# Multi-head grid attention with spatial bias, output projection, residual and layer normalisation

A Trainium2 kernel in raw Bass, and a series of changes to it. Each change is traced through the code, then its result is given.

The kernel works through 16 images of 900 tokens, each as 60 units of two grid rows for one of four head pairs, with scores issued six units ahead. TensorE fills `s_ps` with scores, `pv_ps` with context and two `r_ps` banks with projections, value tiles and output tiles. ScalarE takes exponentials and evicts projections; the vector engine adds the bias, transposes and sums output tiles; gpsimd combines the softmax of the two key halves, splits operands into high and low parts and finds the reciprocal deviation; DMAs move inputs, weights and results. Each engine runs its own program, and explicit semaphores order them: `bank_full` and `bank_free` count the uses of each `r_ps` bank, and counters such as `exp_done`, `weight_done`, `ctx_kept` and `x_lo` guard the shared SBUF slots.

## The inputs

The reference program's inputs, by name, type and shape:

~~~text
x: float32 [16, 30, 30, 512]
L0_conv_wq: float32 [512, 512]
L0_conv_bq: float32 [512]
L0_conv_wk: float32 [512, 512]
L0_conv_bk: float32 [512]
L0_conv_wv: float32 [512, 512]
L0_conv_bv: float32 [512]
L0_conv_wo: float32 [512, 512]
L0_conv_bo: float32 [512]
L0_conv_ln_gamma: float32 [512]
L0_conv_ln_beta: float32 [512]
L0_conv_spatial_bias: float32 [59, 59]
~~~

## The kernel

This version passes the check below. Parts that the changes do not touch are left out, as marked.

~~~python
from contextlib import ExitStack
import concourse.bass as bass
from concourse import mybir
F32 = mybir.dt.float32
F32R = mybir.dt.float32r
ALU = mybir.AluOpType
ACT = mybir.ActivationFunctionType
B, GRID, D, HEADS = 16, 30, 512, 8
S = GRID * GRID
DK = D // HEADS
TT = 128
FULL = S // TT
REST = S - FULL * TT
REST_ROWS = REST * B
NT = FULL + 1
HALF = S // 2
QUAD = 32
BLOCKS = -(-HALF // QUAD)
SK = BLOCKS * QUAD
KT = D // 128
PAIRS = HEADS // 2
PER_PAIR = GRID // 2
UNITS = PAIRS * PER_PAIR
PER_GROUP = 5
PAIR_GROUPS = -(-PER_PAIR // PER_GROUP)
GROUPS = PAIRS * PAIR_GROUPS
BIAS = 2 * GRID - 1
WIN = HALF // GRID + 2 * (PER_PAIR - 1)
EPS = 1e-5
BIG = 3.0e38
CLAMP = 80.0
PARTS = 3
TERMS = [(0, 0), (0, 1), (1, 0)]
KEY, QUERY = 0, 1
PIECES = [(KEY, 0), (KEY, 1), (QUERY, 0), (QUERY, 1)]
AHEAD = 6
RING = 7
STATS = 4
SLOTS = 4
END = UNITS + 10
PV_UNITS = [6, 10, 16, 20, 26, 30, 36, 40, 46, 50, 56, 60]
SPLIT_UNITS = [0, 0, 3, 5, 9, 13, 15]
REST_UNIT = 3
LOAD_X = [19, 21, 25, 28, 31, 33, 35, 37]
X_UNITS = [26, 28, 30, 33, 35, 37, 39, 41]
STAGE_SLOT = [0, 1, 2, 3, 0, 1, 0]
STAGES = 4
LOADS = {5: (1, 0), 7: (1, 1), 9: (1, 2), 11: (1, 3), 21: (2, 0), 23: (2, 1), 25: (2, 2), 27: (2, 3),
         35: (3, 0), 37: (3, 1), 39: (3, 2), 41: (3, 3), 56: (4, 0), 57: (4, 1), 58: (4, 2), 59: (4, 3)}
FINAL_UNITS = [54, 54, 58, 58, 62, 62, 64, 64]
FINAL_EVICT = [57, 57, 61, 61, 64, 65, 66, 67]
def pv_groups(u):
    return [g for g, at in enumerate(PV_UNITS) if at == u]
def pieces(p, js=range(4)):
    return [("piece", p, j) for j in js]
def value(t):
    return ("value", t)
def out(t):
    return ("out", t)
GAPS = {2: [out(0)] + pieces(1, (3,)), 4: [out(1)], 8: [out(2)] + pieces(2, (0,)), 12: [out(3)] + pieces(2, (1,)),
        14: [out(4)] + pieces(2, (2,)), 18: [out(5)] + pieces(2, (3,)), 22: [out(6)] + pieces(3, (0,)), 24: pieces(3, (2, 1)),
        28: pieces(3, (3,)), 32: [value(0), value(1)], 34: [value(2)], 38: [value(3), value(4)], 42: [value(5), value(6)],
        44: pieces(4, (0,)), 48: pieces(4, (1, 2)), 52: pieces(4, (3,)) + pieces(5, (0,)), 54: pieces(5, (1,)),
        58: pieces(5, (2,))}
SEQUENCE = [item for u in sorted(GAPS) for item in GAPS[u]]
EVICT = {item: u + (2 if n and item[0] != "out" else 1) for u in GAPS for n, item in enumerate(GAPS[u])}
XB = 128
X_BLOCKS = XB // QUAD
X_TILES = -(-S // XB)
BANK = {item: n % 2 for n, item in enumerate(SEQUENCE)}
PROLOGUE = [("first_xt", t) for t in range(NT)] + pieces(4) + [value(t) for t in range(NT)] + pieces(5, (0, 1, 2)) + [("bv_wo", 0)]
PROLOGUE_STEPS = {-6: [value(0), value(1), value(2)], -4: [value(3), value(4), value(5)],
                  -2: [value(6), value(7)] + pieces(5, (0, 1, 2)) + [("bv_wo", 0)]}
def bank_of(item):
    if item[0] in ("first_xt", "final"):
        return item[1] % 2
    if item[0] == "bv_wo":
        return 0
    if item == value(FULL):
        return 1 - BANK[value(FULL - 1)]
    return BANK[item]
def wanted(item, first, last):
# ... lines 83 to 87 left out
def background(u, first, last):
    work = [item for item in GAPS.get(u, []) if wanted(item, first, last)]
    if last:
        work += [("final", t) for t in range(NT) if FINAL_UNITS[t] == u]
    return work
def order(first, last):
    return [w for u in range(END) for w in background(u, first, last)]
# ... lines 95 to 99 left out
def out_tiles(u, first, last):
    return [w for w in evicted(u, first, last) if w[0] in ("out", "final")]
def in_bank(items, bank):
    return [w for w in items if bank_of(w) == bank]
BANKS = 2
COUNTS = [[len(in_bank(PROLOGUE, bank)), len(in_bank(order(True, False), bank)),
           len(in_bank(order(False, False), bank))] for bank in range(BANKS)]
class Image:
    def __init__(self, b, first=False, last=False):
        self.b, self.first, self.last = b, first, last
        self.units = END if last else UNITS
        self.order = order(first, last)
    def start(self, bank):
        before, in_first, in_middle = COUNTS[bank]
        return before + (0 if self.first else (self.b - 1) * in_middle + in_first)
    def use(self, item):
        bank = bank_of(item)
        return self.start(bank) + in_bank(self.order, bank).index(item)
    def unit(self, u):
        return self.b * UNITS + u
    def pair(self, p):
        return self.b * PAIRS + p
    def group(self, g):
        return self.b * GROUPS + g
    def live(self, u):
        return not (self.first and u < 0) and not (self.last and u >= UNITS)
    def groups(self, u):
        before = [] if self.first else [(Before(self), g) for g in pv_groups(u + UNITS)]
        return before + [(self, g) for g in pv_groups(u) if u < UNITS or self.last]
    def background(self, u):
        return background(u, self.first, self.last)
    def evicted(self, u):
        return evicted(u, self.first, self.last) if u >= 0 else []
    def out_tiles(self, u):
        return [w for w in out_tiles(u, self.first, self.last) if w[0] == "out"] if u >= 0 else []
    def finals(self, u):
        return [w for w in out_tiles(u, self.first, self.last) if w[0] == "final"] if u >= 0 else []
class Prologue:
    b, first, last = -1, True, False
    def use(self, item):
        return in_bank(PROLOGUE, bank_of(item)).index(item)
    def pair(self, p):
        return p - PAIRS
def images(eng, body):
    im = Image(0, first=True)
    for u in range(-AHEAD, UNITS):
        body(im, u)
    for b in range(1, B - 1):
        im = Image(b)
        for u in range(UNITS):
            body(im, u)
    im = Image(B - 1, last=True)
    for u in range(END):
        body(im, u)
def known(n, least=0):
    return isinstance(n, int) and n <= least
def rows(t):
    return REST_ROWS if t == FULL else TT
def group_of_tile(t):
    return (TT * t + TT - 1) // (2 * GRID) // PER_GROUP
def tiles_to(gi):
    return min(FULL, -(-(gi + 1) * PER_GROUP * 2 * GRID // TT))
def x_rows(t):
    return min(XB, S - XB * t)
def x_tiles_to(token):
    return -(-token // XB)
# ... lines 166 to 170 left out
def x_slot(t):
    return (t + SLOTS - 1) % SLOTS
def slot_uses(i):
    return len([t for t in range(FULL) if t % SLOTS == i])
def group_units(g):
    return min(PER_GROUP, PER_PAIR - g % PAIR_GROUPS * PER_GROUP)
def attention_layernorm(nc, x, wq, bq, wk, bk, wv, bv, wo, bo, gamma, beta, spatial_bias, out):
    x_t = x.rearrange("b h w d -> b (h w) d")
    out_t = out.rearrange("b h w d -> b (h w) d")
    with ExitStack() as ctx:
        def sb(name, shape, dt=F32):
            return ctx.enter_context(nc.sbuf_tensor(name, shape, dt))
        def sem(name):
            return ctx.enter_context(nc.semaphore(name))
        def dram(name, shape, dt):
            return nc.dram_tensor(name, shape, dt, kind="Internal").ap()
# ... lines 187 to 194 left out
        with nc.sbuf_tensor("last_tokens", [TT, NT, D], F32) as last_tokens:
# ... lines 196 to 204 left out
        with nc.sbuf_tensor("x_turned", [128, 2, D], F32) as x_turned:
# ... lines 206 to 238 left out
        def weight_view(flat_ap, at):
            return flat_ap[:, at:at + KT * D].rearrange("p (k n) -> p k n", k=KT)
# ... lines 241 to 247 left out
        s_ps = ctx.enter_context(nc.psum_tensor("s_ps", [128, 2, 2, 512], F32))
        pv_ps = ctx.enter_context(nc.psum_tensor("pv_ps", [128, 2, 512], F32))
        r_ps = ctx.enter_context(nc.psum_tensor("r_ps", [128, BANKS, 512], F32))
# ... lines 251 to 327 left out
        def y_of(t, final):
            return last_tokens[0:rows(t), t, :] if final else y[0:rows(t), t % SLOTS, :]
        def staged(im, t):
            n = rows(t)
            return turned_flat[0:n, t * D:t * D + D] if im is pro else (
                stage[0:n, STAGE_SLOT[t], :] if STAGE_SLOT[t] < 2 else stage_too[0:n, STAGE_SLOT[t] - 2, :])
        def context_of(t):
            if t == FULL:
                return ctx_rest[:, :, :, :].rearrange("p a i b -> p a (i b)")
            return ctx_sb[:, :, t * TT:t * TT + TT]
        def kept_to(i, tile):
            return sum(16 * len(value_parts(t)) for t in range(tile) if STAGE_SLOT[t] == i)
        def kept_in(i, images):
            return kept_to(i, FULL) * images
        def out_no(im, work):
            return FULL * (im.b if work[0] == "final" else im.b - 1) + work[1]
        def columns(half):
            return slice(half * HALF, (half + 1) * HALF)
        @block.sync
        def _(sp):
            def by_rows(w):
                return w.rearrange("(t p) n -> p t n", p=128)
# ... lines 350 to 363 left out
            for a in range(2):
                for r in range(2):
                    row, r0 = 2 * QUAD * a + QUAD * r, 3 + HALF // GRID * r - a
                    lines = bass.AP(tensor=bias_grid.tensor, offset=bias_grid.offset + r0 * BIAS,
                                    ap=[[1, GRID], [1, (WIN - 1) * BIAS + GRID]])
                    sp.dma_start(chunk[row:row + GRID, 0:(WIN - 1) * BIAS + GRID], lines).then_inc(chunk_in, 16)
            sp.wait_ge(pad_cleared, 1)
            for b in range(2):
                for r in range(2):
                    sp.dma_start(v_dram[b, r, HALF:SK, :], stage[0:SK - HALF, 0, :]).then_inc(v_padded, 16)
            def keep_split(kind, first, rest, src, kept):
                sp.wait_ge(lo_done[first], 1)
                for part in range(2):
                    sp.dma_start(w_split[0, :, kind, part, :, :], w_sb[:, kind, part, :, :].bitcast(F32)).then_inc(kept, 16)
                sp.wait_ge(lo_done[rest], 1)
                for p in range(1, PAIRS):
                    for part in range(2):
                        sp.dma_start(w_split[p, :, kind, part, :, :],
                                     src[:, part, :, 128 * p - 128:128 * p].bitcast(F32)).then_inc(kept, 16)
            keep_split(KEY, "wk0", "wk", wk_split, wk_kept)
            sp.dma_start(raw_wo, by_rows(wo)).then_inc(wo_raw, 16)
            def keep_value(im, t):
                sp.wait_ge(v_staged, FULL * (im.b + 1) + t + 1 + (im is not pro))
                if im.b > 0:
                    for i in range(2):
                        sp.wait_ge(v_in[i], 64 * PAIRS // 2 * im.b)
                if t == FULL:
                    sp.dma_start(v_rest.rearrange("i b d -> (i b) d"), staged(im, t)).then_inc(v_rest_kept, 16)
                else:
                    for half, j, r, n in value_parts(t):
                        sp.dma_start(v_dram[(im.b + 1) % 2, half, j:j + n, :], staged(im, t)[r:r + n, :]
                                     ).then_inc(v_kept[STAGE_SLOT[t]], 16)
            def rest_values(b):
                sp.wait_ge(v_rest_kept, 16)
                sp.dma_start(v_dram[b % 2, 1, HALF - REST:HALF, :], v_rest[:, b, :]).then_inc(v_rest_in, 16)
            def load_x(b, t, a):
                n = x_rows(t)
                blocks, m = -(-n // QUAD), min(QUAD, n)
                part = bass.AP(tensor=x.tensor, offset=x.offset + (b * S + XB * t) * D + QUAD * a,
                               ap=[[D, m], [128, KT], [QUAD * D, blocks], [1, QUAD]])
                sp.dma_start(x_nat[QUAD * a:QUAD * a + m, x_slot(t), 0:KT * blocks * QUAD].rearrange(
                    "p (k b c) -> p k b c", k=KT, b=blocks), part).then_inc(x_in[x_slot(t)], 16)
            def load_residual(b, t):
                sp.dma_start(y[:, t % SLOTS, :], x_t[b, t * TT:t * TT + TT, :]
                             ).then_inc(res_in[t % SLOTS], 16)
            def store(im, work):
# ... lines 410 to 416 left out
                else:
                    sp.dma_start(out_t[b, t * TT:t * TT + TT, :], y_of(t, final)).then_inc(stored[t % SLOTS], 16)
            def body(im, u):
                for work in im.evicted(u):
# ... lines 421 to 443 left out
                if not im.last:
                    for t in range(X_TILES):
                        if u == LOAD_X[t] and t >= SLOTS:
                            sp.wait_ge(x_turn, X_TILES * im.b + t - SLOTS + 1)
                        elif u == LOAD_X[t] and im.first:
                            use = ("first_xt", x_slot(t))
                            sp.wait_ge(bank_full[bank_of(use)], pro.use(use) + 1)
                        elif u == LOAD_X[t]:
                            sp.wait_ge(stored[x_slot(t)], 16 * slot_uses(x_slot(t)) * im.b)
# ... lines 453 to 470 left out
        def _(pe):
            def bank_wait(im, use):
                bank, n = bank_of(use), im.use(use)
                if not known(n):
                    pe.wait_ge(bank_free[bank], n)
            def first_xt(t):
                use = ("first_xt", t)
                bank, tile, n = bank_of(use), first_x(t), rows(t)
                bank_wait(pro, use)
                pe.wait_ge(first_x_in[t], 16 * REST if t == FULL else 16)
                for k in range(KT):
                    last = pe.transpose(r_ps[:, bank, k * TT:k * TT + n], tile[0:n, 128 * k:128 * k + 128], ident[0:n, 0:n])
                last.then_inc(bank_full[bank], 1)
            def first_xt_ready(t):
                use = ("first_xt", t)
                pe.wait_ge(bank_free[bank_of(use)], pro.use(use) + 1)
            def piece(im, p, j):
                kind, half = PIECES[j]
                use = ("piece", p, j)
                bank, pair = bank_of(use), im.pair(p)
                bank_wait(im, use)
                if im is pro and j == 0:
                    first_xt_ready(NT - 2)
                    first_xt_ready(NT - 1)
                if p == PAIRS and im is not pro:
                    pe.wait_ge(x_lo, X_TILES * im.b + x_tiles_to(HALF * (half + 1)))
                if half == 0:
                    if known(pair):
                        pe.wait_ge(lo_done[("wk0", "wq0")[kind]], 1)
                    else:
                        pe.wait_ge(w_in[kind], 16 * pair)
                for k in range(KT):
                    for i, (a, c) in enumerate(TERMS):
# ... lines 504 to 506 left out
            def value_tile(im, t):
                bank = bank_of(("value", t))
                n, at = rows(t), TT * t
                bank_wait(im, ("value", t))
                if im is not pro:
                    pe.wait_ge(x_lo, X_TILES * im.b + x_tiles_to(at + TT))
                elif t == 0:
                    pe.wait_ge(lo_done["wv"], 1)
                for k in range(KT):
                    for i, (a, c) in enumerate(TERMS):
# ... lines 517 to 519 left out
            def bv_through_wo(im):
                use = ("bv_wo", 0)
                bank = bank_of(use)
                bank_wait(im, use)
                pe.wait_ge(bv_widened, KT)
                pe.wait_ge(wo_raw, 16)
                for k in range(KT):
                    last = pe.matmul(r_ps[0:TT, bank, :], bv_wide[:, k, :], raw_wo[:, k, :], start=(k == 0), stop=(k == KT - 1))
                last.then_inc(bank_full[bank], 1)
            def out_tile(im, work):
                t = work[1]
                bank = bank_of(work)
                bank_wait(im, work)
                if work[0] == "final":
                    pe.wait_ge(final_lo, t + 1)
                else:
                    pe.wait_ge(split_lo, out_no(im, work) + 1)
                for k in range(KT):
                    for i, (a, c) in enumerate(TERMS):
                        last = pe.matmul(r_ps[0:rows(t), bank, :], ctx_split[:, t % 2, a, k, 0:rows(t)], wo_sb[:, c, k, :],
                                         start=(k == 0 and i == 0), stop=(k == PAIRS - 1 and i == PARTS - 1))
                last.then_inc(bank_full[bank], 1)
            def work_on(im, work):
                if work[0] == "first_xt":
                    first_xt(work[1])
                elif work[0] == "piece":
                    piece(im, work[1], work[2])
                elif work[0] == "value":
                    value_tile(im, work[1])
                elif work[0] == "bv_wo":
                    bv_through_wo(im)
                else:
                    out_tile(im, work)
            def scores(im, u):
                p, v = divmod(u, PER_PAIR)
                unit = im.unit(u)
                if v == 0:
                    of = pro if im.first and u == 0 else im
                    for bank in range(BANKS):
                        mine = pieces(PAIRS if of is pro else p, (3,) if p == 1 else range(4))
                        mine = [of.use(use) + 1 for use in mine if bank_of(use) == bank]
                        if mine:
                            pe.wait_ge(bank_free[bank], max(mine))
                        elif p == 1:
                            pe.wait_ge(bank_free[bank], im.start(bank))
                if not known(unit, 1):
                    pe.wait_ge(scores_min, 2 * (unit - 1))
                for a in range(2):
                    q0 = GRID * (2 * v + a)
                    for r in range(2):
                        row = 2 * QUAD * a + QUAD * r
                        for head in range(2):
                            d = slice(DK * head, DK * head + DK)
                            last = pe.matmul(s_ps[row:row + QUAD, u % 2, head, 0:HALF], q_sb[d, p % 2, q0:q0 + QUAD],
                                             k_sb[d, p % 2, columns(r)], start=True, stop=True, skip_group_check=True)
                last.then_inc(scores_full, 1)
            def context(im, g):
                p, gi = divmod(g, PAIR_GROUPS)
                n, group = group_units(g), im.group(g)
                pe.wait_ge(turned, im.unit(PER_PAIR * p + PER_GROUP * gi + n))
                if gi == 0:
                    pe.wait_ge(v_in[p % 2], 64 * (PAIRS // 2 * im.b + p // 2 + 1))
                if not known(group):
                    pe.wait_ge(ctx_kept, group)
                for j in range(BLOCKS):
                    for a in range(2):
                        half = slice(2 * QUAD * a, 2 * QUAD * a + 2 * QUAD)
                        for head in range(2):
                            d = slice(DK * head, DK * head + DK)
                            last = pe.matmul(pv_ps[d, a, 0:n * GRID].rearrange("d (u w) -> d u w", u=n),
                                             values[half, p % 2, j, d],
                                             prob_t[half, g % 2, 0:n, head, QUAD * j:QUAD * j + GRID],
                                             start=(j == 0), stop=(j == BLOCKS - 1), skip_group_check=True)
                last.then_inc(pv_full, 1)
            pe.wait_ge(ident_ok, 1)
            for t in range(NT):
                work_on(pro, ("first_xt", t))
            for work in pieces(4):
                work_on(pro, work)
            pe.wait_ge(q_cleared, 1)
            def body(im, u):
                if u % 2 == 0:
                    for x in (u + AHEAD, u + AHEAD + 1):
                        if im.live(x):
                            scores(im, x)
                if u < 0:
                    for work in PROLOGUE_STEPS.get(u, []):
                        work_on(pro, work)
                    return
                for of, g in im.groups(u):
                    context(of, g)
                for work in im.background(u):
                    work_on(im, work)
            images(pe, body)
        @block.scalar
        def _(act):
            def weight_hi(name, dst, src, scale=1.0):
                nc.scalar.activation(dst, src, ACT.Copy, scale=scale).then_inc(hi_done[name], 1)
            def by_rows(w):
                return w.rearrange("(t p) n -> p t n", p=128)
            def next_weights(kind, p):
                act.dma_start(w_sb[:, kind, :, :, :].bitcast(F32), w_split[(p + 1) % PAIRS, :, kind]
                              ).then_inc(w_in[kind], 16)
            def first_hi_of(t):
                m, bank = rows(t), bank_of(("first_xt", t))
                act.wait_ge(bank_full[bank], pro.use(("first_xt", t)) + 1)
                turned_x = r_ps[:, bank, 0:KT * TT].rearrange("p (k t) -> p k t", k=KT)[:, :, 0:m]
                if t == FULL:
                    nc.scalar.activation(xt[:, 0, :, FULL * TT:S], turned_x[:, :, 0:m:B], ACT.Copy)
                    nc.scalar.activation(rest_xt[:, 0, :, :], turned_x, ACT.Copy).then_inc(first_hi, 1)
                else:
                    nc.scalar.activation(xt[:, 0, :, t * TT:t * TT + m], turned_x, ACT.Copy).then_inc(first_hi, 1)
            def keep_piece(im, p, j):
                kind, half = PIECES[j]
# ... lines 634 to 643 left out
            def stage_value(im, t):
# ... lines 645 to 658 left out
                act.wait_ge(bank_full[bank], im.use(use) + 1)
                nc.scalar.activation(staged(im, t), r_ps[0:n, bank, :], ACT.Copy).then_inc(bank_free[bank], 1)
                act.wait_ge(bank_free[bank], im.use(use) + 1)
                act.nop(nofuse=True).then_inc(v_staged, 1)
# ... lines 663 to 685 left out
            def ratios(im, x):
                s = im.unit(x) // 2 % STATS
                act.wait_ge(lead_bound, im.unit(x) // 2 + 1)
                nc.scalar.activation(ratio[:, s, :], lead[:, s, :], ACT.Exp).then_inc(ratio_done, 1)
# ... lines 690 to 710 left out
            def final_split(im, t):
                m = rows(t)
                if t == FULL:
                    act.wait_ge(ctx_rest_kept, B)
                else:
                    act.wait_ge(ctx_kept, GROUPS * im.b + GROUPS - PAIR_GROUPS + group_of_tile(t) + 1)
                use = ("final", t - 2) if t >= 2 else ("out", FULL - 1 - t)
                act.wait_ge(bank_full[bank_of(use)], im.use(use) + 1)
                nc.scalar.activation(ctx_split[:, t % 2, 0, :, 0:m], context_of(t), ACT.Copy).then_inc(final_hi, 1)
# ... lines 720 to 746 left out
            def body(im, u):
                for work in im.evicted(u):
                    if work[0] == "piece":
                        keep_piece(im, *work[1:])
                    elif work[0] == "value":
                        stage_value(im, work[1])
                for of, g in im.groups(u - 1):
                    keep_context(of, g)
                if im.live(u + AHEAD):
                    exponentials(im, u + AHEAD)
                if u % 2 and im.live(u + 3):
                    ratios(im, u + 3)
                if im.live(u + 2):
                    normalise(im, u + 2)
                if u < 0:
                    for work in PROLOGUE_STEPS.get(u - 1, []):
                        if work[0] == "value":
                            stage_value(pro, work[1])
                        elif work[0] == "piece":
                            keep_piece(pro, *work[1:])
                    if u == -5:
                        act.wait_ge(wk_kept, 16 * 2 * PAIRS)
                        next_weights(KEY, 0)
                    if u == -2:
                        act.wait_ge(wq_kept, 16 * 2 * PAIRS)
                        next_weights(QUERY, 0)
                    if u == -3:
                        act.wait_ge(wo_raw, 16)
                        weight_hi("wo", wo_sb[:, 0, :, :], raw_wo)
                    return
                if im.first and u == 0:
                    use = ("bv_wo", 0)
                    act.wait_ge(bank_full[bank_of(use)], pro.use(use) + 1)
                    act.wait_ge(lo_done["wo"], 1)
                    for i in range(4):
                        load_values(im, 0, i)
                if u in LOADS and not (im.last and LOADS[u][0] == PAIRS):
                    load_values(im, *LOADS[u])
                for t in range(NT):
                    if im.last and FINAL_UNITS[t] - 1 == u:
                        final_split(im, t)
            images(act, body)
        @block.vector
        def _(dve):
# ... lines 791 to 816 left out
            def turn_x(im, t):
                n, width = X_TILES * im.b + t, KT * QUAD * -(-x_rows(t) // QUAD)
                dve.wait_ge(x_in[x_slot(t)], 64 * (X_TILES // SLOTS * im.b + t // SLOTS + 1))
                if t == 0:
                    of, use = (pro, ("value", FULL)) if im.first else (im, ("out", FULL - 1))
                    dve.wait_ge(bank_full[bank_of(use)], of.use(use) + 1)
                if n >= 2:
                    dve.wait_ge(x_lo, n - 1)
                nc.vector.transpose(out=x_turned[:, t % 2, 0:width], in_=x_nat[:, x_slot(t), 0:width]).then_inc(x_turn, 1)
            def biased_scores(im, u):
                unit, v = im.unit(u), u % PER_PAIR
                s, w0 = im.unit(u) // 2 % STATS, WIN - HALF // GRID - 2 * v
                dve.wait_ge(scores_full, unit + 1)
                if not known(unit, RING - 1):
                    dve.wait_ge(turned, unit + 1 - RING)
                for head in range(2):
                    c = u % 2 * 2 + head
                    nc.vector.tensor_tensor_reduce(
                        prob[:, im.unit(u) % RING, head, 0:HALF], s_ps[:, u % 2, head, 0:HALF],
                        window[:, w0:w0 + HALF // GRID, :].rearrange("p a c -> p (a c)"),
                        1.0, BIG, ALU.add, ALU.min, own[:, s, 0, c:c + 1]).then_inc(scores_min, 1)
            def turn(im, u):
                p, v = divmod(u, PER_PAIR)
                g = PAIR_GROUPS * p + v // PER_GROUP
                group = im.group(g)
                dve.wait_ge(prob_done, 2 * im.unit(u) + 2)
                if im.first and u == 0:
                    for i in range(STAGES):
# ... lines 845 to 848 left out
                nc.vector.transpose(out=prob_t[:, g % 2, v % PER_GROUP, :, :].rearrange("p h k -> p (h k)"),
                                    in_=prob[:, im.unit(u) % RING, :, :].rearrange("p h k -> p (h k)")).then_inc(turned, 1)
            def out_sum(im, work):
                t, final = work[1], work[0] == "final"
                y = y_of(t, final)
                i, m, n = t % SLOTS, rows(t), out_no(im, work) + 1
                bank, use = bank_of(work), im.use(work)
                dve.wait_ge(bank_full[bank], use + 1)
                if final:
                    dve.wait_ge(final_bias, t + 1)
                else:
                    dve.wait_ge(res_bias, n)
                nc.vector.tensor_tensor(y, r_ps[0:m, bank, :], y, ALU.add).then_inc(bank_free[bank], 1)
                dve.wait_ge(bank_free[bank], use + 1)
                nc.vector.bn_stats(stats[0:m, i, :], y).then_inc(stats_done, 1)
                dve.wait_ge(stats_done, n)
                nc.vector.bn_aggr(mean_var[0:m, i, :], stats[0:m, i, :]).then_inc(mean_done, 1)
                dve.wait_ge(mean_done, n)
                nc.vector.scalar_tensor_tensor(out=y, in0=y, scalar=mean_var[0:m, i, 0:1], in1=gamma_all[0:m, :],
                                               op0=ALU.subtract, op1=ALU.mult).then_inc(centred, 1)
            def out_norm(im, work):
                t, n = work[1], out_no(im, work) + 1
                i, m, y = t % SLOTS, rows(t), y_of(t, work[0] == "final")
                dve.wait_ge(centred, n)
                dve.wait_ge(rstd_done, n)
                nc.vector.scalar_tensor_tensor(out=y, in0=y, scalar=rstd[0:m, i:i + 1], in1=beta_all[0:m, :],
                                               op0=ALU.mult, op1=ALU.add).then_inc(shifted, 1)
            def final_split(im, t):
                m, src = rows(t), context_of(t)
                dve.wait_ge(final_hi, t + 1)
                nc.vector.tensor_tensor(ctx_split[:, t % 2, 1, :, 0:m], src, ctx_split[:, t % 2, 0, :, 0:m].bitcast(F32),
                                        ALU.subtract).then_inc(final_lo, 1)
            q_scale = -float(DK) ** -0.5
            dve.wait_ge(line_in, 16)
            nc.vector.memset(grid[:, 0:2 * BIAS], 0.0).then_inc(grid_made, 1)
            weight_lo("wk0", w_sb[:, KEY, 1, :, :], w_sb[:, KEY, 0, :, :], raw_wk[:, :, 0:128])
            for t in range(NT):
                first_lo_of(t)
                if t == 1:
                    weight_lo("wq0", w_sb[:, QUERY, 1, :, :], w_sb[:, QUERY, 0, :, :], raw_wq[:, :, 0:128], q_scale)
                if t % 2:
                    quadrant(t // 2)
            dve.wait_ge(columns_in, 48)
            nc.vector.tensor_scalar(bq_col[:, :], bq_col[:, :], q_scale, None, ALU.mult).then_inc(bq_scaled, 1)
            weight_lo("wv", wv_sb[:, 1, :, :], wv_sb[:, 0, :, :], raw_wv)
            weight_lo("wk", wk_split[:, 1], wk_split[:, 0], raw_wk[:, :, 128:D])
# ... lines 895 to 899 left out
            dve.wait_ge(lo_done["wv"], 1)
            dve.wait_ge(window_made, 1)
            nc.vector.memset(prob[:, :, :, HALF:SK], 0.0).then_inc(prob_cleared, 1)
            dve.wait_ge(prob_cleared, 1)
            def body(im, u):
                if im.live(u + AHEAD):
                    biased_scores(im, u + AHEAD)
                if im.live(u):
                    turn(im, u)
                for t in range(X_TILES):
                    if X_UNITS[t] - 1 == u and not im.last:
                        turn_x(im, t)
                if u < 0:
                    if u == -3:
                        weight_lo("wo", wo_sb[:, 1, :, :], wo_sb[:, 0, :, :], raw_wo)
                    if u == -1:
                        dve.wait_ge(small_in, 16 * 3)
                        use = ("bv_wo", 0)
                        bank = bank_of(use)
                        dve.wait_ge(bank_full[bank], pro.use(use) + 1)
                        nc.vector.tensor_tensor(bo_all[:, :], r_ps[0:TT, bank, :], bo_all[:, :], ALU.add
                                                ).then_inc(bank_free[bank], 1)
                        dve.wait_ge(bank_free[bank], pro.use(use) + 1)
                        dve.wait_ge(lo_done["wo"], 1)
                    return
                for work in im.evicted(u):
                    if work[0] in ("out", "final"):
                        out_sum(im, work)
                for work in im.out_tiles(u - 2) + im.finals(u - 1):
                    out_norm(im, work)
                for t in range(NT):
                    if im.last and FINAL_UNITS[t] - 1 == u:
                        final_split(im, t)
            images(dve, body)
        @block.gpsimd
        def _(pool):
            nc.gpsimd.memset(ident[:, :], 0.0).then_inc(ident_zero, 1)
            nc.gpsimd.memset(minus_half, -0.5).then_inc(ident_zero, 1)
            nc.gpsimd.memset(eps_col, EPS).then_inc(ident_zero, 1)
            nc.gpsimd.memset(minus_one[:, :], -1.0).then_inc(ident_zero, 1)
            pool.wait_ge(ident_zero, 4)
            nc.gpsimd.affine_select(out=ident[:, :], in_=ident[:, :], compare_op=ALU.not_equal, fill=1.0, base=0,
                                    pattern=[[-1, 128]], channel_multiplier=1).then_inc(ident_ok, 1)
            nc.gpsimd.memset(chunk, 0.0).then_inc(chunk_cleared, 1)
            nc.gpsimd.memset(q_sb[:, :, S:S + 2], 0.0).then_inc(q_cleared, 1)
            nc.gpsimd.memset(stage[:, :, :], 0.0).then_inc(pad_cleared, 1)
            pool.wait_ge(chunk_in, 64)
            mirrored = bass.AP(tensor=chunk.tensor, offset=chunk.offset + GRID - 1,
                               ap=[[chunk.ap[0][0], 128], [BIAS, WIN], [-1, GRID]])
            nc.gpsimd.tensor_copy(window[:, :, :], mirrored).then_inc(window_made, 1)
            def leads(im, x):
                s, n = im.unit(x) // 2 % STATS, im.unit(x) // 2 + 1
                pool.wait_ge(exp_done, 4 * n)
                if known(n, 1):
                    pool.wait_ge(window_made, 1)
                else:
                    pool.wait_ge(weight_done, n - 1)
                for a in range(4):
                    c = a ^ 1
                    nc.gpsimd.tensor_copy(other[QUAD * a:QUAD * a + QUAD, s, :, :], own[QUAD * c:QUAD * c + QUAD, s, :, :]
                                          ).then_inc(exchanged, 1)
                pool.wait_ge(exchanged, 4 * n)
                nc.gpsimd.tensor_tensor(lead[:, s, :], own[:, s, 0, :], other[:, s, 0, :], ALU.subtract
                                        ).then_inc(lead_found, 1)
                pool.wait_ge(lead_found, n)
                nc.gpsimd.tensor_scalar(lead[:, s, :], lead[:, s, :], CLAMP, None, ALU.min).then_inc(lead_bound, 1)
            def totals(im, x):
                s, n = im.unit(x) // 2 % STATS, im.unit(x) // 2 + 1
                pool.wait_ge(ratio_done, n)
                nc.gpsimd.tensor_tensor(total[:, s, :], ratio[:, s, :], other[:, s, 1, :], ALU.mult
                                        ).then_inc(other_scaled, 1)
                pool.wait_ge(other_scaled, n)
                nc.gpsimd.tensor_tensor(total[:, s, :], total[:, s, :], own[:, s, 1, :], ALU.add).then_inc(total_done, 1)
                pool.wait_ge(total_done, n)
                nc.gpsimd.tensor_tensor(weight[:, s, :], total[:, s, :], minus_one[:, :], ALU.pow).then_inc(weight_done, 1)
            def split_context(im, work):
                t, m, n = work[1], rows(work[1]), out_no(im, work)
                pool.wait_ge(ctx_kept, GROUPS * (im.b - 1) + GROUPS - PAIR_GROUPS + group_of_tile(t) + 1)
                if t >= 2:
                    use = (work[0], t - 2)
                    pool.wait_ge(bank_full[bank_of(use)], im.use(use) + 1)
                src = context_of(t)
                nc.gpsimd.tensor_copy(ctx_split[:, t % 2, 0, :, 0:m], src).then_inc(split_hi, 1)
                pool.wait_ge(split_hi, n + 1)
                nc.gpsimd.tensor_tensor(ctx_split[:, t % 2, 1, :, 0:m], src, ctx_split[:, t % 2, 0, :, 0:m].bitcast(F32),
                                        ALU.subtract).then_inc(split_lo, 1)
            def x_split_hi(im, t):
                n, m = X_TILES * im.b + t, x_rows(t)
                for half in range(2):
                    if t == (0, HALF // XB)[half]:
                        for j in (half, 2 + half):
                            use = ("piece", PAIRS - 1, j)
                            pool.wait_ge(bank_full[bank_of(use)], im.use(use) + 1)
                pool.wait_ge(x_turn, n + 1)
                turned_x = x_turned[:, t % 2, 0:KT * QUAD * -(-m // QUAD)].rearrange("p (k t) -> p k t", k=KT)[:, :, 0:m]
                nc.gpsimd.tensor_copy(xt[:, 0, :, XB * t:XB * t + m], turned_x).then_inc(x_hi, 1)
            def x_split_lo(im, t):
                n, m = X_TILES * im.b + t, x_rows(t)
                turned_x = x_turned[:, t % 2, 0:KT * QUAD * -(-m // QUAD)].rearrange("p (k t) -> p k t", k=KT)[:, :, 0:m]
                pool.wait_ge(x_hi, n + 1)
                nc.gpsimd.tensor_tensor(xt[:, 1, :, XB * t:XB * t + m], turned_x,
                                        xt[:, 0, :, XB * t:XB * t + m].bitcast(F32), ALU.subtract).then_inc(x_lo, 1)
            def keep_rest(b):
                pool.wait_ge(ctx_kept, GROUPS * (b + 1))
                nc.gpsimd.tensor_copy(ctx_rest[:, :, :, b], ctx_sb[:, :, FULL * TT:S]).then_inc(ctx_rest_kept, 1)
            def add_bias(im, work):
                t, final = work[1], work[0] == "final"
                y = y_of(t, final)
                if final:
                    pool.wait_ge(last_in[t], 16 * REST if t == FULL else 16)
                    nc.gpsimd.tensor_tensor(y, y, bo_all[0:rows(t), :], ALU.add).then_inc(final_bias, 1)
                else:
                    pool.wait_ge(res_in[t % SLOTS], 16 * (slot_uses(t % SLOTS) * (im.b - 1) + t // SLOTS + 1))
                    nc.gpsimd.tensor_tensor(y, y, bo_all[0:rows(t), :], ALU.add).then_inc(res_bias, 1)
            def reciprocal_std(im, work):
                t, n = work[1], out_no(im, work) + 1
                i, m = t % SLOTS, rows(t)
                pool.wait_ge(mean_done, n)
                nc.gpsimd.tensor_tensor(var_eps[0:m, i:i + 1], mean_var[0:m, i, 1:2], eps_col[0:m, :], ALU.add
                                        ).then_inc(eps_done, 1)
                pool.wait_ge(eps_done, n)
                nc.gpsimd.tensor_tensor(rstd[0:m, i:i + 1], var_eps[0:m, i:i + 1], minus_half[0:m, :], ALU.pow
                                        ).then_inc(rstd_done, 1)
            def body(im, u):
                if u % 2 == 0 and im.live(u + 2):
                    totals(im, u + 2)
                if u % 2 == 0 and im.live(u + 4):
                    leads(im, u + 4)
                if u < 0:
                    if u == -1:
                        use = ("bv_wo", 0)
                        pool.wait_ge(bank_free[bank_of(use)], pro.use(use) + 1)
                    return
                for work in im.out_tiles(u - 1) + im.finals(u):
                    reciprocal_std(im, work)
                for t in range(X_TILES):
                    if X_UNITS[t] == u and not im.last:
                        x_split_hi(im, t)
                        x_split_lo(im, t)
                for work in (im.out_tiles(1) if u == 0 else []) + im.out_tiles(u + 2):
                    add_bias(im, work)
                if u == REST_UNIT and not im.first:
                    keep_rest(im.b - 1)
                if u == UNITS + 1 and im.last:
                    keep_rest(im.b)
                for t in range(FULL):
                    if SPLIT_UNITS[t] == u and not im.first:
                        split_context(im, ("out", t))
                for t in range(NT):
                    if u == X_UNITS[-1] + t and im.last:
                        add_bias(im, ("final", t))
            images(pool, body)
class Before:
    def __init__(self, im):
        self.b, self.first = im.b - 1, im.b == 1
    def unit(self, u):
        return self.b * UNITS + u
    def pair(self, p):
        return self.b * PAIRS + p
    def group(self, g):
        return self.b * GROUPS + g
_INS = ["x", "L0_conv_wq", "L0_conv_bq", "L0_conv_wk", "L0_conv_bk", "L0_conv_wv", "L0_conv_bv", "L0_conv_wo",
        "L0_conv_bo", "L0_conv_ln_gamma", "L0_conv_ln_beta", "L0_conv_spatial_bias"]
def kernel(**inputs):
# ... lines 1064 to 1069 left out
    for name in _INS:
        a = _np.ascontiguousarray(inputs[name])
        arrays[f"in_{name}"] = a
        args.append(nc.dram_tensor(f"in_{name}", a.shape, _mybir.dt.from_np(a.dtype), kind="ExternalInput").ap())
    out = nc.dram_tensor("out", (B, GRID, GRID, D), _mybir.dt.float32, kind="ExternalOutput").ap()
# ... lines 1075 to 1078 left out
~~~

## The check

Each version is built for the chip and then run in the instruction-level simulator with its race detector on. The run must end, and the outputs must be finite and agree with the reference within bounds. A version can fail by a data race (a PSUM bank conflict among them), a semaphore race, a deadlock, NaN or inf, wrong values, a read of memory that it has not written, or a refusal by the build. The simulator fills memory that was never written with NaN and refuses most reads of bytes that still belong to an earlier tile.

## Change 1, to the kernel above

~~~diff
--- before.py
+++ after.py
@@ -32,6 +32,7 @@
 PARTS = 3
 TERMS = [(0, 0), (0, 1), (1, 0)]
 KEY, QUERY = 0, 1
+NEEDS = {0: (0, 1, 2), HALF // (2 * GRID): (3,)}
 PIECES = [(KEY, 0), (KEY, 1), (QUERY, 0), (QUERY, 1)]
 AHEAD = 6
 RING = 7
@@ -39,7 +40,7 @@
 SLOTS = 4
 END = UNITS + 10
 PV_UNITS = [6, 10, 16, 20, 26, 30, 36, 40, 46, 50, 56, 60]
-SPLIT_UNITS = [0, 0, 3, 5, 9, 13, 15]
+SPLIT_UNITS = [-3, -1, 3, 5, 9, 13, 15]
 REST_UNIT = 3
 LOAD_X = [19, 21, 25, 28, 31, 33, 35, 37]
 X_UNITS = [26, 28, 30, 33, 35, 37, 39, 41]
@@ -57,20 +58,20 @@
     return ("value", t)
 def out(t):
     return ("out", t)
-GAPS = {2: [out(0)] + pieces(1, (3,)), 4: [out(1)], 8: [out(2)] + pieces(2, (0,)), 12: [out(3)] + pieces(2, (1,)),
+GAPS = {2: [out(0)] + pieces(1, (2,)), 4: [out(1)] + pieces(1, (3,)), 8: [out(2)] + pieces(2, (0,)), 12: [out(3)] + pieces(2, (1,)),
         14: [out(4)] + pieces(2, (2,)), 18: [out(5)] + pieces(2, (3,)), 22: [out(6)] + pieces(3, (0,)), 24: pieces(3, (2, 1)),
         28: pieces(3, (3,)), 32: [value(0), value(1)], 34: [value(2)], 38: [value(3), value(4)], 42: [value(5), value(6)],
-        44: pieces(4, (0,)), 48: pieces(4, (1, 2)), 52: pieces(4, (3,)) + pieces(5, (0,)), 54: pieces(5, (1,)),
-        58: pieces(5, (2,))}
+        44: pieces(4, (0,)), 48: pieces(4, (1, 2)), 52: pieces(4, (3,)), 54: pieces(5, (0,)), 58: pieces(5, (1,))}
 SEQUENCE = [item for u in sorted(GAPS) for item in GAPS[u]]
 EVICT = {item: u + (2 if n and item[0] != "out" else 1) for u in GAPS for n, item in enumerate(GAPS[u])}
 XB = 128
 X_BLOCKS = XB // QUAD
 X_TILES = -(-S // XB)
 BANK = {item: n % 2 for n, item in enumerate(SEQUENCE)}
-PROLOGUE = [("first_xt", t) for t in range(NT)] + pieces(4) + [value(t) for t in range(NT)] + pieces(5, (0, 1, 2)) + [("bv_wo", 0)]
+EARLY = [j for j in range(4) if ("piece", PAIRS + 1, j) in SEQUENCE]
+PROLOGUE = [("first_xt", t) for t in range(NT)] + pieces(4) + [value(t) for t in range(NT)] + pieces(5, EARLY) + [("bv_wo", 0)]
 PROLOGUE_STEPS = {-6: [value(0), value(1), value(2)], -4: [value(3), value(4), value(5)],
-                  -2: [value(6), value(7)] + pieces(5, (0, 1, 2)) + [("bv_wo", 0)]}
+                  -2: [value(6), value(7)] + pieces(5, EARLY) + [("bv_wo", 0)]}
 def bank_of(item):
     if item[0] in ("first_xt", "final"):
         return item[1] % 2
@@ -553,14 +554,14 @@
             def scores(im, u):
                 p, v = divmod(u, PER_PAIR)
                 unit = im.unit(u)
-                if v == 0:
-                    of = pro if im.first and u == 0 else im
+                if v in NEEDS:
+                    of = im if p else pro if im.first else Image(im.b - 1, first=im.b == 1)
                     for bank in range(BANKS):
-                        mine = pieces(PAIRS if of is pro else p, (3,) if p == 1 else range(4))
+                        mine = pieces(p or PAIRS, [j for j in NEEDS[v] if p != 1 or j not in EARLY])
                         mine = [of.use(use) + 1 for use in mine if bank_of(use) == bank]
                         if mine:
                             pe.wait_ge(bank_free[bank], max(mine))
-                        elif p == 1:
+                        elif p == 1 and v == 0:
                             pe.wait_ge(bank_free[bank], im.start(bank))
                 if not known(unit, 1):
                     pe.wait_ge(scores_min, 2 * (unit - 1))
@@ -1045,6 +1046,8 @@
                 for t in range(FULL):
                     if SPLIT_UNITS[t] == u and not im.first:
                         split_context(im, ("out", t))
+                    if SPLIT_UNITS[t] == u - UNITS and not im.last:
+                        split_context(Image(im.b + 1), ("out", t))
                 for t in range(NT):
                     if u == X_UNITS[-1] + t and im.last:
                         add_bias(im, ("final", t))
~~~

The change moves pieces in GAPS, derives EARLY from SEQUENCE, splits the waits in scores by NEEDS, and issues split_context for tiles 0 and 1 in the preceding image. Two things are to be checked: whether scores waits on bank_free for every piece it reads from q_sb and k_sb, and whether the early split_context finds its part of ctx_sb written and its ctx_split slot free.

`NEEDS` is `{0: (0, 1, 2), 7: (3,)}`. Query columns end at 421 for v = 6 and pass 450 at v = 7, where piece 3 is first read. For pair 1, with `EARLY` equal to [0, 1], the wait for piece (1, 2) on bank 1 covers the earlier piece (5, 1) there, and `im.start(bank)` covers piece (5, 0) on bank 0. Unit 7 of a later image looks up piece (4, 3) in the preceding `Image`, which issued it. Every piece is awaited.

`split_context` takes tiles 0 and 1 at units 57 and 59 of image b, behind `ctx_kept` at 12b + 10. That includes groups 0, 3, 6 and 9, which hold 300 tokens of each pair; 256 are read. From image 1 on, the slots were last read by out tiles 6 and 5, at units 22 and 18; image 0 issues no out tiles. At unit 26 `x_split_hi` waited for `bank_full` of piece (3, 0), issued behind out tile 6, and the Trainium skill, in "TensorE: Matmul & The Clock Gate", states that matmuls complete in program order. Both slots are free.

Verdict: it passes the check.

Result: the version passed the check.

## Change 2, on top of change 1

~~~diff
--- before.py
+++ after.py
@@ -48,8 +48,9 @@
 STAGES = 4
 LOADS = {5: (1, 0), 7: (1, 1), 9: (1, 2), 11: (1, 3), 21: (2, 0), 23: (2, 1), 25: (2, 2), 27: (2, 3),
          35: (3, 0), 37: (3, 1), 39: (3, 2), 41: (3, 3), 56: (4, 0), 57: (4, 1), 58: (4, 2), 59: (4, 3)}
-FINAL_UNITS = [54, 54, 58, 58, 62, 62, 64, 64]
-FINAL_EVICT = [57, 57, 61, 61, 64, 65, 66, 67]
+FINAL_UNITS = [55, 55, 60, 60, 62, 63, 64, 65]
+WARM_UNITS = [38, 42, 44, 48, 52, 54, 58]
+FINAL_EVICT = [60, 60, 62, 63, 64, 65, 66, 67]
 def pv_groups(u):
     return [g for g, at in enumerate(PV_UNITS) if at == u]
 def pieces(p, js=range(4)):
@@ -540,6 +541,13 @@
                         last = pe.matmul(r_ps[0:rows(t), bank, :], ctx_split[:, t % 2, a, k, 0:rows(t)], wo_sb[:, c, k, :],
                                          start=(k == 0 and i == 0), stop=(k == PAIRS - 1 and i == PARTS - 1))
                 last.then_inc(bank_full[bank], 1)
+            def warm(im, n):
+                bank = n % BANKS
+                bank_wait(im, ("final", bank))
+                for k in range(KT):
+                    for a, c in TERMS:
+                        pe.matmul(r_ps[:, bank, :], wo_sb[:, a, k, 0:128], wo_sb[:, c, k, :],
+                                  start=(k == 0 and (a, c) == TERMS[0]), stop=(k == KT - 1 and (a, c) == TERMS[-1]))
             def work_on(im, work):
                 if work[0] == "first_xt":
                     first_xt(work[1])
@@ -611,6 +619,8 @@
                     context(of, g)
                 for work in im.background(u):
                     work_on(im, work)
+                if im.last and u in WARM_UNITS:
+                    warm(im, WARM_UNITS.index(u))
             images(pe, body)
         @block.scalar
         def _(act):
@@ -874,11 +884,6 @@
                 dve.wait_ge(rstd_done, n)
                 nc.vector.scalar_tensor_tensor(out=y, in0=y, scalar=rstd[0:m, i:i + 1], in1=beta_all[0:m, :],
                                                op0=ALU.mult, op1=ALU.add).then_inc(shifted, 1)
-            def final_split(im, t):
-                m, src = rows(t), context_of(t)
-                dve.wait_ge(final_hi, t + 1)
-                nc.vector.tensor_tensor(ctx_split[:, t % 2, 1, :, 0:m], src, ctx_split[:, t % 2, 0, :, 0:m].bitcast(F32),
-                                        ALU.subtract).then_inc(final_lo, 1)
             q_scale = -float(DK) ** -0.5
             dve.wait_ge(line_in, 16)
             nc.vector.memset(grid[:, 0:2 * BIAS], 0.0).then_inc(grid_made, 1)
@@ -928,9 +933,6 @@
                         out_sum(im, work)
                 for work in im.out_tiles(u - 2) + im.finals(u - 1):
                     out_norm(im, work)
-                for t in range(NT):
-                    if im.last and FINAL_UNITS[t] - 1 == u:
-                        final_split(im, t)
             images(dve, body)
         @block.gpsimd
         def _(pool):
@@ -984,6 +986,11 @@
                 pool.wait_ge(split_hi, n + 1)
                 nc.gpsimd.tensor_tensor(ctx_split[:, t % 2, 1, :, 0:m], src, ctx_split[:, t % 2, 0, :, 0:m].bitcast(F32),
                                         ALU.subtract).then_inc(split_lo, 1)
+            def final_split(im, t):
+                m, src = rows(t), context_of(t)
+                pool.wait_ge(final_hi, t + 1)
+                nc.gpsimd.tensor_tensor(ctx_split[:, t % 2, 1, :, 0:m], src, ctx_split[:, t % 2, 0, :, 0:m].bitcast(F32),
+                                        ALU.subtract).then_inc(final_lo, 1)
             def x_split_hi(im, t):
                 n, m = X_TILES * im.b + t, x_rows(t)
                 for half in range(2):
@@ -1051,6 +1058,8 @@
                 for t in range(NT):
                     if u == X_UNITS[-1] + t and im.last:
                         add_bias(im, ("final", t))
+                    if u == FINAL_UNITS[t] - 1 and im.last:
+                        final_split(im, t)
             images(pool, body)
 class Before:
     def __init__(self, im):
~~~

The change reschedules the final tiles, moves final_split from the vector engine to gpsimd, and adds warm matmuls into r_ps at WARM_UNITS in the last image. Two things are to be checked: whether final_split's place in the gpsimd order lets every wait on final_hi and final_lo be met, and whether each final tile's sums stay in their r_ps bank until out_sum has read them.

ScalarE raises `final_hi` and gpsimd waits for it at the same units, `FINAL_UNITS[t] - 1`: 54, 54, 59, 59, 61, 62, 63, 64. ScalarE's wait for the matmuls of tile t - 2 looks at least one unit back, and `reciprocal_std`, ahead of `final_split` in the gpsimd body, needs only tiles split earlier. TensorE asks for `final_lo` one unit later. These waits can all be met.

Final tile 0 is summed into bank 0 at unit 55, and `FINAL_EVICT[0]` is 60. Unit 58 has index 6 in `WARM_UNITS`, so `warm` there also takes bank 0. Its `bank_wait` asks for `bank_free[0]` at `im.use(("final", 0))`, the count tile 0 itself awaited, so it passes at once. Twelve matmuls, the first with `start`, write all 512 columns over tile 0's sums.

`out_sum` follows `bank_full[0]` only to tile 0's own last matmul; `warm` raises nothing. Its read and these writes share a bank and every quadrant without order, which the Trainium skill's "PSUM — Partial Sum Buffer" calls a collision.

Verdict: it fails with a data race.

Result: the version failed with a data race.

~~~text
PsumBankConflict: PSUM bank conflict (core 0): DVE READ(r_ps) and the earlier PE WRITE(r_ps) both use PSUM bank 6, partitions 0-31, and nothing orders them: the earlier instruction is PE instruction #24972 and engine DVE is only synchronized with PE instructions through #24960. Two engines may not access one 2048-byte PSUM bank within the same 32-partition quadrant at the same time, reads included and whether or not their bytes overlap (here partitions 0-127 on PE and 0-127 on DVE): the bank is one single-ported RAM per partition and the hardware does not arbitrate. On trn2 the NEFF runs to completion and NRT reports TRAINIUM_NC_ERROR_TYPE_PSUM_COLLISION (NRT_EXEC_COMPLETED_WITH_ERR, code 1004), a colliding read can return corrupted data and a colliding Activation or DVE write is mostly dropped; measured for every pairing of a PE write, an Activation read or write and a DVE read or write in one block, clean across quadrants and across banks. Order the two with a semaphore wait, or put them on different banks. (neuron-cc's scheduler fences such pairs, in a pass concourse does not run; Tile serializes the accesses to each PSUM bank.)
[cut]
~~~

## Change 3, on top of change 1

~~~diff
--- before.py
+++ after.py
@@ -48,8 +48,8 @@
 STAGES = 4
 LOADS = {5: (1, 0), 7: (1, 1), 9: (1, 2), 11: (1, 3), 21: (2, 0), 23: (2, 1), 25: (2, 2), 27: (2, 3),
          35: (3, 0), 37: (3, 1), 39: (3, 2), 41: (3, 3), 56: (4, 0), 57: (4, 1), 58: (4, 2), 59: (4, 3)}
-FINAL_UNITS = [54, 54, 58, 58, 62, 62, 64, 64]
-FINAL_EVICT = [57, 57, 61, 61, 64, 65, 66, 67]
+FINAL_UNITS = [55, 55, 60, 60, 62, 63, 64, 65]
+FINAL_EVICT = [60, 60, 62, 63, 64, 65, 66, 67]
 def pv_groups(u):
     return [g for g, at in enumerate(PV_UNITS) if at == u]
 def pieces(p, js=range(4)):
@@ -70,8 +70,8 @@
 BANK = {item: n % 2 for n, item in enumerate(SEQUENCE)}
 EARLY = [j for j in range(4) if ("piece", PAIRS + 1, j) in SEQUENCE]
 PROLOGUE = [("first_xt", t) for t in range(NT)] + pieces(4) + [value(t) for t in range(NT)] + pieces(5, EARLY) + [("bv_wo", 0)]
-PROLOGUE_STEPS = {-6: [value(0), value(1), value(2)], -4: [value(3), value(4), value(5)],
-                  -2: [value(6), value(7)] + pieces(5, EARLY) + [("bv_wo", 0)]}
+PROLOGUE_STEPS = {-6: [value(0), value(1), value(2)], -4: [value(3), value(4), value(5), value(6)],
+                  -2: [value(7)] + pieces(5, EARLY) + [("bv_wo", 0)]}
 def bank_of(item):
     if item[0] in ("first_xt", "final"):
         return item[1] % 2
@@ -561,7 +561,7 @@
                         mine = [of.use(use) + 1 for use in mine if bank_of(use) == bank]
                         if mine:
                             pe.wait_ge(bank_free[bank], max(mine))
-                        elif p == 1 and v == 0:
+                        elif p == 1:
                             pe.wait_ge(bank_free[bank], im.start(bank))
                 if not known(unit, 1):
                     pe.wait_ge(scores_min, 2 * (unit - 1))
@@ -874,11 +874,6 @@
                 dve.wait_ge(rstd_done, n)
                 nc.vector.scalar_tensor_tensor(out=y, in0=y, scalar=rstd[0:m, i:i + 1], in1=beta_all[0:m, :],
                                                op0=ALU.mult, op1=ALU.add).then_inc(shifted, 1)
-            def final_split(im, t):
-                m, src = rows(t), context_of(t)
-                dve.wait_ge(final_hi, t + 1)
-                nc.vector.tensor_tensor(ctx_split[:, t % 2, 1, :, 0:m], src, ctx_split[:, t % 2, 0, :, 0:m].bitcast(F32),
-                                        ALU.subtract).then_inc(final_lo, 1)
             q_scale = -float(DK) ** -0.5
             dve.wait_ge(line_in, 16)
             nc.vector.memset(grid[:, 0:2 * BIAS], 0.0).then_inc(grid_made, 1)
@@ -928,9 +923,6 @@
                         out_sum(im, work)
                 for work in im.out_tiles(u - 2) + im.finals(u - 1):
                     out_norm(im, work)
-                for t in range(NT):
-                    if im.last and FINAL_UNITS[t] - 1 == u:
-                        final_split(im, t)
             images(dve, body)
         @block.gpsimd
         def _(pool):
@@ -984,6 +976,11 @@
                 pool.wait_ge(split_hi, n + 1)
                 nc.gpsimd.tensor_tensor(ctx_split[:, t % 2, 1, :, 0:m], src, ctx_split[:, t % 2, 0, :, 0:m].bitcast(F32),
                                         ALU.subtract).then_inc(split_lo, 1)
+            def final_split(im, t):
+                m, src = rows(t), context_of(t)
+                pool.wait_ge(final_hi, t + 1)
+                nc.gpsimd.tensor_tensor(ctx_split[:, t % 2, 1, :, 0:m], src, ctx_split[:, t % 2, 0, :, 0:m].bitcast(F32),
+                                        ALU.subtract).then_inc(final_lo, 1)
             def x_split_hi(im, t):
                 n, m = X_TILES * im.b + t, x_rows(t)
                 for half in range(2):
@@ -1051,6 +1048,8 @@
                 for t in range(NT):
                     if u == X_UNITS[-1] + t and im.last:
                         add_bias(im, ("final", t))
+                    if u == FINAL_UNITS[t] - 1 and im.last:
+                        final_split(im, t)
             images(pool, body)
 class Before:
     def __init__(self, im):
~~~

The change reschedules the final tiles, moves final_split to gpsimd, shifts value(6) one prologue step earlier, and drops the v == 0 condition from a wait in scores. Two things are to be checked: whether stage_value frees the banks that the four value tiles at step -4 need, and whether final_split on gpsimd is ordered so that final_hi, final_lo and bank_free waits can all be met.

Values 3, 4, 5 and 6 take banks 0, 1, 0, 1 as uses 7, 8, 8 and 9. Values 5 and 6 therefore wait for `bank_free` 8 on bank 0 and 9 on bank 1, which `stage_value` of values 3 and 4 raises. ScalarE stages the same list in the same order at step -3, and the scores of unit 3 stand ahead of these tiles on TensorE. Value 7 at step -2 waits for value 5. Every bank comes free. At v = 7 of pair 1 the wider `elif` repeats the `im.start(bank)` count already awaited at v = 0.

`final_split` runs on ScalarE and gpsimd at units 54, 54, 59, 59, 61, 62, 63 and 64, one unit ahead of each tile's matmuls. ScalarE needs `bank_full` of tile t - 2, issued at least one unit back; tile 7 also needs `keep_rest` from unit 61. TensorE's `bank_free` wait needs `out_sum` of tile t - 2, whose matmuls lie two or more units back. `reciprocal_std` needs those same sums. Each link points to earlier work, so no circle closes. The last `leads`, at unit 54, stands ahead of the first `final_split` in the gpsimd body, so none of its copies across partitions follows a `final_split`.

Verdict: it passes the check.

Result: the version passed the check.

## Change 4, to the kernel above

~~~diff
--- before.py
+++ after.py
@@ -58,7 +58,7 @@
 def out(t):
     return ("out", t)
 GAPS = {2: [out(0)] + pieces(1, (3,)), 4: [out(1)], 8: [out(2)] + pieces(2, (0,)), 12: [out(3)] + pieces(2, (1,)),
-        14: [out(4)] + pieces(2, (2,)), 18: [out(5)] + pieces(2, (3,)), 22: [out(6)] + pieces(3, (0,)), 24: pieces(3, (2, 1)),
+        14: [out(4)] + pieces(2, (2,)), 18: [out(5)] + pieces(2, (3,)), 22: [out(6)] + pieces(3, (0,)), 24: pieces(3, (1, 2)),
         28: pieces(3, (3,)), 32: [value(0), value(1)], 34: [value(2)], 38: [value(3), value(4)], 42: [value(5), value(6)],
         44: pieces(4, (0,)), 48: pieces(4, (1, 2)), 52: pieces(4, (3,)) + pieces(5, (0,)), 54: pieces(5, (1,)),
         58: pieces(5, (2,))}
~~~

The change swaps the order of pieces 1 and 2 of pair 3 at unit 24, which also exchanges their banks and eviction units. Two things are to be checked: whether x_split_hi still waits for every piece that reads the xt columns it overwrites, and whether the bank_full and bank_free counts used for these pieces match the order in which the tensor engine issues them.

`x_split_hi` names its pieces: at t = 0 it waits for pieces (3, 0) and (3, 2), at t = `HALF // XB` = 3 for (3, 1) and (3, 3). Tiles 0 to 2 write columns 0 to 383, inside half 0; tile 3 is the first to reach column 450. The four pieces are issued at units 22, 24, 24 and 28, behind all other readers of the old `xt`, and TensorE completes matmuls in program order. Piece (3, 1) now stands ahead of (3, 2), so the first wait covers it too. No column is overwritten early.

`BANK`, `EVICT` and `Image.use` all derive from `GAPS`, and TensorE issues from the same list. Piece (3, 1) becomes entry 13 of `SEQUENCE`, bank 1, eviction 25; (3, 2) is entry 14, bank 0, eviction 26. Bank 1 runs out(6), (3, 1), (3, 3), with evictions at 23 and 25 before unit 28. Bank 0 runs (3, 0), (3, 2), value(0); (3, 0) is evicted at 24, where (3, 2) waits for it. Each bank gains and loses one piece, so `COUNTS` keeps its values.

Verdict: it passes the check.

Result: the version passed the check.

## Change 5, on top of change 1

~~~diff
--- before.py
+++ after.py
@@ -1024,8 +1024,8 @@
             def body(im, u):
                 if u % 2 == 0 and im.live(u + 2):
                     totals(im, u + 2)
-                if u % 2 == 0 and im.live(u + 4):
-                    leads(im, u + 4)
+                if u % 2 and im.live(u + 3):
+                    leads(im, u + 3)
                 if u < 0:
                     if u == -1:
                         use = ("bv_wo", 0)
@@ -1046,8 +1046,6 @@
                 for t in range(FULL):
                     if SPLIT_UNITS[t] == u and not im.first:
                         split_context(im, ("out", t))
-                    if SPLIT_UNITS[t] == u - UNITS and not im.last:
-                        split_context(Image(im.b + 1), ("out", t))
                 for t in range(NT):
                     if u == X_UNITS[-1] + t and im.last:
                         add_bias(im, ("final", t))
~~~

The change issues leads one unit later, at odd units with u + 3, and removes the split_context call made for the following image. Two things are to be checked: whether lead_bound still arrives in time for ratios and totals without a cycle of waits, and whether split_context runs for every tile listed in SPLIT_UNITS so that split_hi and split_lo reach the counts awaited.

At odd u gpsimd issues `leads(im, u + 3)`, and ScalarE awaits its `lead_bound` in the same unit. The `exp_done` it needs comes from exponentials issued at u - 3 and u - 2; `totals` follows at u + 1. No circle arises.

`SPLIT_UNITS` starts with -3 and -1, and later images start at unit 0, so tiles 0 and 1 are never split. In image 1 out tile 0 waits for `split_lo` at 1, while gpsimd, splitting tile 2 at unit 3, waits for `bank_full` of out tile 0: a deadlock. Image 0 breaks earlier.

At its unit 26 gpsimd issues `totals(im, 28)`, then `x_split_hi` and `x_split_lo`. At unit 27 `leads(im, 30)` waits for `weight_done` at 15, raised ahead of `x_split_lo`; gpsimd never waits for `x_lo`. The Trainium skill's "GPSIMD Engine Reference" says consecutive Pool instructions are no barrier between Q7 cores. The copy into `other` rows 0 to 31 has core 0 read partitions 32-47 of `own` while core 2 can still read those partitions for the subtraction. That is an unordered access.

Verdict: it fails with a data race.

Result: the version failed with a data race.

~~~text
RaceCondition: Serialization hazard (Pool instruction with Q7 core 2 reading SBUF partitions 32-47 then Pool instruction with Q7 core 0 reading SBUF partitions 32-47): the earlier instruction is Pool instruction #151 and engine Pool is only synchronized with Pool instructions through #150 when the current instruction issues; two Q7 cores both reading, or both writing, the same 16 SBUF partitions at the same time can corrupt data and hang the Pool engine (seen on trn2 hardware). Make the Pool engine wait for the earlier instruction's completion before it issues the current one.
Earlier instruction:
[cut]
~~~

## Change 6, to the kernel above

~~~diff
--- before.py
+++ after.py
@@ -950,10 +950,6 @@
             def leads(im, x):
                 s, n = im.unit(x) // 2 % STATS, im.unit(x) // 2 + 1
                 pool.wait_ge(exp_done, 4 * n)
-                if known(n, 1):
-                    pool.wait_ge(window_made, 1)
-                else:
-                    pool.wait_ge(weight_done, n - 1)
                 for a in range(4):
                     c = a ^ 1
                     nc.gpsimd.tensor_copy(other[QUAD * a:QUAD * a + QUAD, s, :, :], own[QUAD * c:QUAD * c + QUAD, s, :, :]
~~~

The change removes from leads the wait on window_made for the first pair of units and on weight_done for later ones. Two things are to be checked: whether earlier readers of other[:, s] and lead[:, s] have finished when leads overwrites those slots, and whether the remaining waits on exp_done and ratio_done order later reuse of total and weight after the earlier ALU.pow.

`s` cycles over `STATS` = 4, so pair n reuses the slots of pair n - 4. `totals` of that pair waited for `ratio_done`, which follows ScalarE's read of `lead`, and for `other_scaled`, which follows its own read of `other`. Those readers are finished.

The `ALU.pow` of pair n reads `total` and writes `weight`. Before pair n + 4 reuses either, `totals` of pair n + 1 waits for `other_scaled`, from an instruction queued behind that `pow` on every Q7 core. This reuse is ordered too.

What `weight_done` also gave was completion of the `pow` directly ahead of `leads`. At u = -2 `totals(im, 0)` ends in `pow`, and `leads(im, 2)` follows with n = 2, its copies waiting only for `exp_done` at 8. ScalarE's exponentials of units 0 to 3 are issued by step -3 and say nothing about that `pow`. Its core 2 reads partitions 32-47. The first copy writes `other` rows 0 to 31 from `own` rows 32 to 63, so core 0 reads partitions 32-47 as well. The cores run independently, and two of them may now read one block at once.

Verdict: it fails with a data race.

Result: the version failed with a data race.

~~~text
RaceCondition: Serialization hazard (Pool instruction with Q7 core 2 reading SBUF partitions 32-47 then Pool instruction with Q7 core 0 reading SBUF partitions 32-47): the earlier instruction is Pool instruction #23 and engine Pool is only synchronized with Pool instructions through #22 when the current instruction issues; two Q7 cores both reading, or both writing, the same 16 SBUF partitions at the same time can corrupt data and hang the Pool engine (seen on trn2 hardware). Make the Pool engine wait for the earlier instruction's completion before it issues the current one.
Earlier instruction:
I-46955 :  PL TensorTensor wait:S[total_done]>=1 out=[dt.float32@weight_set:[[16, 128], [1, 4]]] in=[dt.float32@lead_set:[[16, 128], [1, 4]], dt.float32@minus_one_set:[[4, 128], [1, 4]]] op=AluOpType.pow  update:S[weight_done]++1
Current instruction:
[cut]
~~~

## Change 7, on top of change 3

~~~diff
--- before.py
+++ after.py
@@ -49,6 +49,7 @@
 LOADS = {5: (1, 0), 7: (1, 1), 9: (1, 2), 11: (1, 3), 21: (2, 0), 23: (2, 1), 25: (2, 2), 27: (2, 3),
          35: (3, 0), 37: (3, 1), 39: (3, 2), 41: (3, 3), 56: (4, 0), 57: (4, 1), 58: (4, 2), 59: (4, 3)}
 FINAL_UNITS = [55, 55, 60, 60, 62, 63, 64, 65]
+WARM_UNITS = [38, 42, 44, 48, 52, 54]
 FINAL_EVICT = [60, 60, 62, 63, 64, 65, 66, 67]
 def pv_groups(u):
     return [g for g, at in enumerate(PV_UNITS) if at == u]
@@ -70,8 +71,8 @@
 BANK = {item: n % 2 for n, item in enumerate(SEQUENCE)}
 EARLY = [j for j in range(4) if ("piece", PAIRS + 1, j) in SEQUENCE]
 PROLOGUE = [("first_xt", t) for t in range(NT)] + pieces(4) + [value(t) for t in range(NT)] + pieces(5, EARLY) + [("bv_wo", 0)]
-PROLOGUE_STEPS = {-6: [value(0), value(1), value(2)], -4: [value(3), value(4), value(5), value(6)],
-                  -2: [value(7)] + pieces(5, EARLY) + [("bv_wo", 0)]}
+PROLOGUE_STEPS = {-6: [value(0), value(1), value(2)], -4: [value(3), value(4), value(5)],
+                  -2: [value(6), value(7)] + pieces(5, EARLY) + [("bv_wo", 0)]}
 def bank_of(item):
     if item[0] in ("first_xt", "final"):
         return item[1] % 2
@@ -540,6 +541,13 @@
                         last = pe.matmul(r_ps[0:rows(t), bank, :], ctx_split[:, t % 2, a, k, 0:rows(t)], wo_sb[:, c, k, :],
                                          start=(k == 0 and i == 0), stop=(k == PAIRS - 1 and i == PARTS - 1))
                 last.then_inc(bank_full[bank], 1)
+            def warm(im, n):
+                bank = n % BANKS
+                bank_wait(im, ("final", bank))
+                for k in range(KT):
+                    for a, c in TERMS:
+                        pe.matmul(r_ps[:, bank, :], wo_sb[:, a, k, 0:128], wo_sb[:, c, k, :],
+                                  start=(k == 0 and (a, c) == TERMS[0]), stop=(k == KT - 1 and (a, c) == TERMS[-1]))
             def work_on(im, work):
                 if work[0] == "first_xt":
                     first_xt(work[1])
@@ -561,7 +569,7 @@
                         mine = [of.use(use) + 1 for use in mine if bank_of(use) == bank]
                         if mine:
                             pe.wait_ge(bank_free[bank], max(mine))
-                        elif p == 1:
+                        elif p == 1 and v == 0:
                             pe.wait_ge(bank_free[bank], im.start(bank))
                 if not known(unit, 1):
                     pe.wait_ge(scores_min, 2 * (unit - 1))
@@ -611,6 +619,8 @@
                     context(of, g)
                 for work in im.background(u):
                     work_on(im, work)
+                if im.last and u in WARM_UNITS:
+                    warm(im, WARM_UNITS.index(u))
             images(pe, body)
         @block.scalar
         def _(act):
~~~

The change adds warm matmuls of wo_sb into r_ps at six WARM_UNITS in the last image, and restores the earlier PROLOGUE_STEPS and v == 0 condition. Two things are to be checked: whether each warm write falls after its r_ps bank's previous reader and before the first final tile there, and whether the restored prologue order keeps bank_free waits and stage_value evictions in step.

`warm` uses bank 0 at units 38, 44 and 52, bank 1 at 42, 48 and 54. Its `bank_wait(im, ("final", bank))` asks that all uses ahead of final tile 0 or 1 be freed. In the last image nothing raises `x_lo`, so value tiles and pieces of pairs 4 and 5 have no place in `order`; the last uses ahead are piece (3, 3), evicted at 29, and piece (3, 1), evicted at 26. Both finals are issued at unit 55, behind all six on TensorE, whose matmuls complete in program order. They begin with `start`, and `out_sum` waits for their `bank_full`. `warm` raises no semaphore, so counts stand.

`PROLOGUE` keeps its order; only the step of value 6 moves. At -2 values 6 and 7 are use 9 of banks 1 and 0, freed by staging values 4 and 5 at -3. Pieces (5, 1) and (5, 0), use 10, wait for values 6 and 7, staged at -1; `bv_wo`, use 11, waits for piece (5, 0). The wait dropped at v = 7 of pair 1 repeated the count awaited at v = 0.

Verdict: it passes the check.

Result: the version passed the check.
